# A change to a kernel

A Trainium2 kernel in raw Bass. Each change is traced through the code before it is run; then its result is given, and at the end why.

## The inputs

From the reference program:

~~~python
kernel_name = 'mk_lm_tower_d2_tok_ids1024_r4_1f61da'
~~~

The reference program's inputs, by name, type and shape:

~~~text
x: int32 [8, 256]
L0_tok_head_weight_proj: float32 [256, 256]
L0_tok_head_weight: float32 [256, 5002]
L0_tok_tail_weight_proj_0: float32 [256, 64]
L0_tok_tail_weight_0: float32 [64, 15000]
L0_tok_tail_weight_proj_1: float32 [256, 16]
L0_tok_tail_weight_1: float32 [16, 30000]
L0_attn_Wq: float32 [4, 256, 256]
L0_attn_bq: float32 [4, 256]
L0_attn_Wk: float32 [4, 256, 256]
L0_attn_bk: float32 [4, 256]
L0_attn_Wv: float32 [4, 256, 256]
L0_attn_bv: float32 [4, 256]
L0_attn_Wo: float32 [4, 256, 256]
L0_attn_bo: float32 [4, 256]
L0_attn_ln1_s: float32 [4, 256]
L0_attn_ln1_b: float32 [4, 256]
L0_attn_W1: float32 [4, 256, 1024]
L0_attn_b1: float32 [4, 1024]
L0_attn_W2: float32 [4, 1024, 256]
L0_attn_b2: float32 [4, 256]
L0_attn_ln2_s: float32 [4, 256]
L0_attn_ln2_b: float32 [4, 256]
L0_ffn_Ws1: float32 [256, 128]
L0_ffn_Ws2: float32 [128, 256]
L0_ffn_W1: float32 [8, 256, 128]
L0_ffn_W2: float32 [8, 128, 256]
L0_ffn_Wr: float32 [256, 8]
L1_attn_Wq: float32 [16, 16, 16]
L1_attn_Wp: float32 [256, 256]
L1_attn_bp: float32 [256]
L1_ffn_gate_weight: float32 [64, 256]
L1_ffn_e_bias: float32 [64]
L1_ffn_w1: float32 [64, 128, 256]
L1_ffn_w2: float32 [64, 256, 128]
L1_ffn_w3: float32 [64, 128, 256]
L1_ffn_shared_gate: float32 [256, 256]
L1_ffn_shared_up: float32 [256, 256]
L1_ffn_shared_down: float32 [256, 256]
~~~

## The kernel

This version passes the check below. Parts that the changes do not touch are left out, as marked.

~~~python
import numpy as np
import concourse.bass as bass
from concourse import mybir
from contextlib import ExitStack
F32 = mybir.dt.float32
BF16 = mybir.dt.bfloat16
I32 = mybir.dt.int32
U32 = mybir.dt.uint32
ALU = mybir.AluOpType
ACT = mybir.ActivationFunctionType
AX = mybir.AxisListType
P = 128
# ... lines 13 to 15 left out
NT = T // P
CH = 512
NC = T // CH
# ... lines 19 to 46 left out
def normalise(dve, chain, src, stats, mv, veps, eps, veps_ready, rstd_ready, rstd_count, rstd, dst, carrier):
# ... lines 48 to 55 left out
    dve.tensor_scalar(veps[:, 0:n], mv[:, 0:n, 1], eps, None, ALU.add).then_inc(veps_ready, 1)
    dve.wait_ge(rstd_ready, rstd_count)
    for j in range(n):
        last = dve.tensor_scalar(dst[:, j, :], src[:, j, :], mv[:, j, 0:1], rstd[:, j:j + 1],
                                 ALU.subtract, ALU.mult)
    return last
def embed_phase(nc, ctx0, g, a):
    ctx = ExitStack()
    with nc.cleanup_on_exit(), ctx:
# ... lines 65 to 77 left out
        veps = sb("e_veps", [P, TPC])
        rstd = sb("e_rstd", [P, TPC])
        mhalf = sb("e_mhalf", [P, TPC])
# ... lines 81 to 94 left out
        s_ve = sem("e_veps_ready")
        s_rs = sem("e_rstd_ready")
# ... lines 97 to 113 left out
        def _(pool):
            make_identity(nc, ident, s_id, pool)
            pool.memset(g["ones"][:, :], 1.0)
            pool.memset(mhalf[:, :], -0.5).then_inc(s_mh, 1)
            pool.wait_ge(s_idx, 1)
            pool.wait_ge(s_mh, 1)
            def norm(c):
                pool.wait_ge(s_ve, c + 1)
                pool.tensor_tensor(rstd[:, :], veps[:, :], mhalf[:, :], ALU.pow).then_inc(s_rs, 1)
# ... lines 123 to 136 left out
        def _(dve):
# ... lines 138 to 144 left out
            for c in range(NC):
# ... lines 146 to 149 left out
                normalise(dve, chain, hc, stats, mv, veps, 1e-5, s_ve, s_rs, c + 1, rstd, xn, g["carrier"]).then_inc(s_xn, 1)
        @block.tensor
        def _(pe):
# ... lines 153 to 162 left out
            def xn_transposed(c):
                pe.wait_ge(s_xn, c + 1)
                if c:
                    pe.wait_ge(s_xc, c)
                to_columns(pe, pX, xn, ident).then_inc(s_xt, 1)
            rows_transposed(0)
            for t in range(NT):
# ... lines 170 to 179 left out
                if t % TPC == LATE and t > TPC:
                    xn_transposed(t // TPC - 1)
            xn_transposed(NC - 1)
# ... lines 183 to 203 left out
def normaliser(dve, chain, last_stats, h, stats, mv, veps, eps, veps_ready, rstd_ready, rstd):
# ... lines 205 to 208 left out
    dve.tensor_scalar(veps[:, :], mv[:, :, 1], eps, None, ALU.add).then_inc(veps_ready, 1)
    dve.wait_ge(rstd_ready, 1)
    def rows_scaled(c, dst):
        for j in range(TPC):
            t = c * TPC + j
            last = dve.tensor_scalar(dst[:, j, :], h[:, t, :], mv[:, t, 0:1], rstd[:, t:t + 1], ALU.subtract, ALU.mult)
# ... lines 215 to 230 left out
def blocks_phase(nc, ctx0, g, a):
    ctx = ExitStack()
    with nc.cleanup_on_exit(), ctx:
# ... lines 234 to 270 left out
        veps = sb("b_veps", [P, TPC])
        rstd = sb("b_rstd", [P, TPC])
        mhalf = sb("b_mhalf", [P, TPC])
# ... lines 274 to 294 left out
        s_ve = sem("b_veps_ready")
        s_rs = sem("b_rstd_ready")
# ... lines 297 to 505 left out
        def _(pool):
            pool.memset(mhalf[:, :], -0.5).then_inc(s_mh, 1)
# ... lines 508 to 510 left out
            with pool.Fori(0, ITEMS) as i:
                for j in range(2):
                    pool.wait_ge(s_ve, 2 * i + j + 1)
                    pool.tensor_tensor(rstd[:, :], veps[:, :], mhalf[:, :], ALU.pow).then_inc(s_rs, 1)
# ... lines 515 to 518 left out
        def _(dve):
# ... lines 520 to 522 left out
            def body(s, l):
# ... lines 524 to 533 left out
                if ln1(s):
                    n += 1
                    dve.wait_ge(s_n, 2 * NC * l + n)
                    last = normalise(dve, chain, pN, stats, mv, veps, 1e-6, s_ve, s_rs, 2 * NC * l + n, rstd, xn[0], g["carrier"])
# ... lines 538 to 540 left out
                if ln2(s):
                    n += 1
                    dve.wait_ge(s_n, 2 * NC * l + n)
                    last = normalise(dve, chain, pN, stats, mv, veps, 1e-6, s_ve, s_rs, 2 * NC * l + n, rstd, xn[1], g["carrier"])
# ... lines 545 to 588 left out
def shared0_phase(nc, ctx0, g, a):
    ctx = ExitStack()
    with ctx:
# ... lines 592 to 603 left out
        veps = sb("f_veps", [P, NT])
        rstd = sb("f_rstd", [P, NT])
        mhalf = sb("f_mhalf", [P, NT])
# ... lines 607 to 625 left out
        s_ve = sem("f_veps_ready")
        s_rs = sem("f_rstd_ready")
# ... lines 628 to 641 left out
        s_c = sem("f_count_done")
# ... lines 643 to 649 left out
        def _(pe):
# ... lines 651 to 654 left out
            def xn_transposed(c):
                pe.wait_ge(s_xn, c + 1)
                if c:
                    pe.wait_ge(s_x, c)
                to_columns(pe, pR, xn, ident).then_inc(s_r, 1)
            xn_transposed(0)
            for c in range(NC):
# ... lines 662 to 676 left out
                if c + 1 < NC:
                    xn_transposed(c + 1)
# ... lines 679 to 685 left out
            pe.matmul(pL[:, 0:1], g["ones"][:, :], most[:, :], start=True, stop=True).then_inc(s_c, 1)
        @block.scalar
        def _(act):
            def x_copied(c):
                act.wait_ge(s_r, c + 1)
                for k in range(KD):
                    last = act.activation(XT[:, k, c * CH:(c + 1) * CH], pR[k][:, :], ACT.Copy)
                last.then_inc(s_x, 1)
            x_copied(0)
            for c in range(NC):
# ... lines 696 to 699 left out
                if c + 1 < NC:
                    x_copied(c + 1)
# ... lines 702 to 704 left out
        def _(pool):
            pool.memset(mhalf[:, :], -0.5).then_inc(s_mh, 1)
            pool.wait_ge(s_mh, 1)
            pool.wait_ge(s_ve, 1)
            pool.tensor_tensor(rstd[:, :], veps[:, :], mhalf[:, :], ALU.pow).then_inc(s_rs, 1)
        @block.vector
        def _(dve):
# ... lines 712 to 719 left out
            rows_scaled = normaliser(dve, chain, last, h, stats, mv, veps, 1e-5, s_ve, s_rs, rstd)
# ... lines 721 to 745 left out
            dve.wait_ge(s_c, 1)
# ... lines 747 to 810 left out
            with dve.If(any_routed > 0):
                dve.sem_inc(s_ha, 1)
                with dve.Fori(0, EXPERTS0) as e:
                    dve.tensor_copy(pe_col[:, :], prob[:, :, bass.ds(e, 1)]).then_inc(s_pr, 1)
                    dve.wait_ge(s_pr, e + 1)
                    for c in range(NC):
                        dve.wait_ge(s_re, NC * e + c + 1)
                        dve.tensor_tensor(act2[:, :], relu[:, :], relu[:, :], ALU.mult).then_inc(s_sq, 1)
                        dve.wait_ge(s_d, NC * e + c + 2)
                        for j in range(TPC):
                            t = c * TPC + j
                            last = dve.scalar_tensor_tensor(h[:, t, :], pD[:, j, :], pe_col[:, t:t + 1], h[:, t, :],
                                                            ALU.mult, ALU.add)
                        last.then_inc(s_ha, 1)
                        dve.wait_ge(s_ha, NC * e + c + 2)
                dve.nop()
HEADS = 16
DH = 16
SEQS = T // SEQ
SPLIT = 3
LEFT = (0, 0, 1, 1, 0, 2, 1, 2)
RIGHT = (0, 1, 0, 1, 2, 0, 2, 1)
QUAD = 4
HW = P // QUAD
PACKS = 3
def queries_phase(nc, ctx0, g, a):
    ctx = ExitStack()
    with ctx:
        def sb(name, shape, dt=F32):
            return ctx.enter_context(nc.sbuf_tensor(name, shape, dt))
        def pb(name, shape, dt=F32):
            return ctx.enter_context(nc.psum_tensor(name, shape, dt))
        def sem(name):
            return ctx.enter_context(nc.semaphore(name))
        ident, h, qn = g["ident"], g["h"], g["qn"]
        wq = sb("q_wq", [P, KD, P])
        stats = sb("q_stats", [P, NT, 6])
        mv = sb("q_mv", [P, NT, 2])
        veps = sb("q_veps", [P, NT])
        rstd = sb("q_rstd", [P, NT])
        mhalf = sb("q_mhalf", [P, NT])
        xn = sb("q_xn", [P, 2, TPC, D])
        xT = sb("q_xT", [P, 2, KD, CH])
        part = sb("q_part", [P, 2, SPLIT, KD, CH], BF16)
        rest = sb("q_rest", [P, KD, CH])
        pR = [pb(f"q_pR{i}", [P, CH]) for i in range(KD)]
        pQ = [pb(f"q_pQ{i}", [P, CH]) for i in range(KD)]
        pN = [pb(f"q_pN{i}", [P, 2, D]) for i in range(2)]
        s_z = sem("q_weights_zeroed")
        s_w = sem("q_weights_loaded")
        s_c = sem("q_constants_made")
        s_dve = sem("q_dve_steps")
        s_ve = sem("q_veps_ready")
        s_rs = sem("q_rstd_ready")
        s_xn = sem("q_xn_ready")
        s_r = sem("q_xn_transposed")
        s_x = sem("q_xT_ready")
        s_q = sem("q_projected")
        s_n = sem("q_rows_projected")
        s_p1 = sem("q_part1_ready")
        s_r1 = sem("q_rest_ready")
        s_p2 = sem("q_part2_ready")
        s_p3 = sem("q_part3_ready")
        s_ne = sem("q_rows_ready")
        s_st = [sem(f"q_parts{i}_stored") for i in range(2)]
        block = ctx.enter_context(nc.Block())
        @block.sync
        def _(sp):
            sp.wait_ge(s_z, 1)
            for hd in range(HEADS):
                p0 = hd % 8 * DH
                sp.dma_start(wq[p0:p0 + DH, hd // 8, p0:p0 + DH], a["wq1"][hd]).then_inc(s_w, 16)
            for c in range(NC):
                sp.wait_ge(s_p3, c + 1)
                for i in range(SPLIT):
                    sp.dma_start(g["qparts"][i].rearrange("(k p) t -> p k t", p=P)[:, :, c * CH:(c + 1) * CH],
                                 part[:, c % 2, i, :, :]).then_inc(s_st[c % 2], 16)
            for i in range(2):
                sp.wait_ge(s_st[i], 16 * SPLIT * NC // 2)
        @block.gpsimd
# ... lines 891 to 904 stand in the diff
            pe.wait_ge(s_w, 16 * HEADS)
            def xn_transposed(c):
                pe.wait_ge(s_xn, c + 1)
                if c:
                    pe.wait_ge(s_x, c)
# ... lines 910 to 917 stand in the diff
                for k in range(KD):
                    last = pe.matmul(pQ[k][:, :], wq[:, k, :], xT[:, c % 2, k, :], start=True, stop=True)
                last.then_inc(s_q, 1)
                if c:
                    pe.wait_ge(s_ne, c)
                for j in range(TPC):
                    for k in range(KD):
# ... lines 925 to 930 stand in the diff
                act.wait_ge(s_r, c + 1)
                if c >= 2:
                    act.wait_ge(s_n, c - 1)
                for k in range(KD):
                    last = act.activation(xT[:, c % 2, k, :], pR[k][:, :], ACT.Copy)
# ... lines 936 to 943 stand in the diff
                for k in range(KD):
                    last = act.activation(part[:, c % 2, 0, k, :], pQ[k][:, :], ACT.Copy)
# ... lines 946 to 951 stand in the diff
            dve.tensor_copy(g["ident_b"][:, :], ident[:, :]).then_inc(s_dve, 1)
            chain.n += 1
            for t in range(NT):
                last = dve.bn_stats(stats[:, t, :], h[:, t, :])
            rows_scaled = normaliser(dve, chain, last, h, stats, mv, veps, 1e-5, s_ve, s_rs, rstd)
            rows_scaled(0, xn[:, 0, :, :]).then_inc(s_xn, 1)
            for c in range(NC):
                if c + 1 < NC:
                    if c >= 1:
                        dve.wait_ge(s_r, c)
                    rows_scaled(c + 1, xn[:, (c + 1) % 2, :, :]).then_inc(s_xn, 1)
                dve.wait_ge(s_p1, c + 1)
                if c:
                    dve.wait_ge(s_p3, c)
                for k in range(KD):
                    last = dve.tensor_tensor(rest[:, k, :], pQ[k][:, :], part[:, c % 2, 0, k, :], ALU.subtract)
                last.then_inc(s_r1, 1)
                dve.wait_ge(s_n, c + 1)
                for i in range(2):
                    last = dve.tensor_copy(qn[:, c * TPC + 2 * i:c * TPC + 2 * i + 2, :, :],
                                           pN[i][:, :, :].rearrange("p a (h d) -> p a h d", d=DH))
                last.then_inc(s_ne, 1)
                dve.wait_ge(s_p2, c + 1)
                dve.wait_ge(s_r1, c + 1)
                dve.tensor_tensor(part[:, c % 2, 2, :, :], rest[:, :, :], part[:, c % 2, 1, :, :], ALU.subtract).then_inc(s_p3, 1)
            dve.wait_ge(s_ne, NC)
def attention_phase(nc, ctx0, g, a):
    ctx = ExitStack()
    with ctx:
        def sb(name, shape, dt=F32):
            return ctx.enter_context(nc.sbuf_tensor(name, shape, dt))
        def pb(name, shape, dt=F32):
            return ctx.enter_context(nc.psum_tensor(name, shape, dt))
        def sem(name):
            return ctx.enter_context(nc.semaphore(name))
        ident, h, qn, sel = g["ident"], g["h"], g["qn"], g["sel"]
        NTS = SEQ // P
        QUADS = HEADS // QUAD
        wp = sb("a_wp", [P, KD, D])
        bp = sb("a_bp", [1, D])
        one = sb("a_one", [1, P])
        left = sb("a_left", [P, PACKS, HEADS, SEQ], BF16)
        right = sb("a_right", [P, PACKS, HEADS, SEQ], BF16)
        qs = sb("a_qs", [P, PACKS, NTS, HEADS, HW])
        nmax = sb("a_nmax", [P, NTS, HEADS])
        nrest = sb("a_nrest", [P, NTS, HEADS])
        npart = sb("a_npart", [P, NTS, P], BF16)
        nT = sb("a_nT", [P, PACKS, SEQ], BF16)
        ET = sb("a_ET", [P, 4, NTS, SEQ])
        OT = sb("a_OT", [P, 2, SEQ])
        rrec = sb("a_rrec", [P, QUADS, NTS, QUAD])
        y = sb("a_y", [P, NTS, D])
        yT = sb("a_yT", [P, KD, SEQ])
        pA = [pb(f"a_pA{i}", [P, NTS, SEQ]) for i in range(2)]
        pB = [pb(f"a_pB{i}", [P, NTS, SEQ]) for i in range(2)]
        pO = [pb(f"a_pO{i}", [P, SEQ]) for i in range(2)]
        pR = pb("a_pR", [P, NTS, P])
        pC = pb("a_pC", [P, KD, SEQ])
        pM = pC[:, 0, :].bitcast(BF16)[:, 0:SEQ]
        pH = pC[:, :, :].rearrange("p k t -> p (k t)").rearrange("p (n d) -> p n d", d=D)
        s_w = sem("a_weights_loaded")
        s_one = sem("a_constants_made")
        s_pk = [sem(f"a_packs{i}_loaded") for i in range(PACKS)]
        s_qs = sem("a_qs_ready")
        s_s = sem("a_scores_done")
        s_m = sem("a_max_ready")
        s_nr = sem("a_max_parts_ready")
        s_sp = sem("a_max_rest_ready")
        s_nt = sem("a_max_transposed")
        s_nte = sem("a_maxT_ready")
        s_b = sem("a_shifted_done")
        s_e = sem("a_exp_ready")
        s_o = sem("a_heads_done")
        s_ot = sem("a_quad_copied")
        s_r = sem("a_quad_transposed")
        s_rr = sem("a_sums_inverted")
        s_y = sem("a_y_ready")
        s_yt = sem("a_y_transposed")
        s_yte = sem("a_yT_ready")
        s_p = sem("a_projected")
# ... lines 1032 to 1177 left out
                    if hd in (5, 9, 13):
                        quad_copied(i, l, hd // QUAD - 1)
                    if i and hd == 1:
                        quad_copied(i - 1, l, QUADS - 1)
                    if i and hd == 6:
                        y_copied(i - 1, l)
                if i < SEQS - 1:
                    maxima_copied(i + 1, l)
            maxima_copied(0, 0)
            sequences(act, body)
            quad_copied(SEQS - 1, 0, QUADS - 1)
            y_copied(SEQS - 1, 0)
        @block.vector
        def _(dve):
            def maximum(i, l, hd):
                dve.wait_ge(s_s, HEADS * (PACKS * l + i) + hd + 1)
                dve.tensor_reduce(nmax[:, :, hd], pA[hd % 2][:, :, :], AX.X, ALU.max, negate=True).then_inc(s_m, 1)
            def split(i, l):
                n = PACKS * l + i
                dve.wait_ge(s_m, HEADS * (n + 1))
                if i:
                    dve.wait_ge(s_nt, n)
                dve.tensor_copy(npart[:, :, 0:HEADS], nmax[:, :, :]).then_inc(s_nr, 1)
                dve.wait_ge(s_nr, 3 * n + 1)
                dve.tensor_tensor(nrest[:, :, :], nmax[:, :, :], npart[:, :, 0:HEADS], ALU.subtract).then_inc(s_sp, 1)
                dve.wait_ge(s_sp, n + 1)
                dve.tensor_copy(npart[:, :, HEADS:2 * HEADS], nrest[:, :, :]).then_inc(s_nr, 1)
                dve.wait_ge(s_nr, 3 * n + 2)
                dve.tensor_tensor(npart[:, :, 2 * HEADS:SPLIT * HEADS], nrest[:, :, :], npart[:, :, HEADS:2 * HEADS], ALU.subtract)\
                    .then_inc(s_nr, 1)
            def divide(i, l, k):
                n = QUADS * (PACKS * l + i) + k
                quad = pR[:, :, :].rearrange("p t (g c) -> p t g c", c=HW)
                dve.wait_ge(s_r, n + 3)
                dve.reciprocal(rrec[:, k, :, :], quad[:, :, :, DH]).then_inc(s_rr, 1)
                dve.wait_ge(s_rr, n + 1)
                if k == 0 and i:
                    dve.wait_ge(s_yt, PACKS * l + i)
                dve.tensor_tensor(y[:, :, k * QUAD * DH:(k + 1) * QUAD * DH].rearrange("p t (g d) -> p t g d", d=DH),
                                  quad[:, :, :, 0:DH], rrec[:, k, :, :].unsqueeze(3).to_broadcast([P, NTS, QUAD, DH]), ALU.mult)\
                    .then_inc(s_y, 1)
            def add(i, l):
                n = PACKS * l + i
                dve.wait_ge(s_p, n + 1)
                rows = h[:, NTS * i:NTS * (i + 1), :] if isinstance(l, int) else h[:, bass.ds(NTS * n, NTS), :]
                dve.tensor_tensor(rows, rows, pH[:, :, :], ALU.add).then_inc(s_h, 1)
            def body(i, l):
                for hd in range(HEADS):
                    if i < SEQS - 1 and hd < HEADS - 1:
                        if hd == 0:
                            maximum(i + 1, l, 0)
                        maximum(i + 1, l, hd + 1)
                        if hd == HEADS - 2:
                            split(i + 1, l)
                    if hd in (7, 11, 15):
                        divide(i, l, hd // QUAD - 1)
                    if i and hd == 3:
                        divide(i - 1, l, QUADS - 1)
                    if i and hd == 9:
                        add(i - 1, l)
            dve.wait_ge(s_one, 4)
            dve.sem_inc(s_y, 1)
            for i in range(2):
                dve.sem_inc(s_r, 1)
            for i in range(4):
                dve.sem_inc(s_o, 1)
            for hd in range(HEADS):
                maximum(0, 0, hd)
            split(0, 0)
            sequences(dve, body)
            divide(SEQS - 1, 0, QUADS - 1)
            add(SEQS - 1, 0)
            dve.wait_ge(s_h, SEQS)
NEXP = 64
TOPK = 8
CAP = 256
NG = 8
TG = 4
EPG = NEXP // NG
ROUTE_SCALE = 2.5
# ... lines 1258 to 1264 stand in the diff
def router_phase(nc, ctx0, g, a):
    ctx = ExitStack()
    with ctx:
        def sb(name, shape, dt=F32):
            return ctx.enter_context(nc.sbuf_tensor(name, shape, dt))
        def pb(name, shape, dt=F32):
            return ctx.enter_context(nc.psum_tensor(name, shape, dt))
        def sem(name):
            return ctx.enter_context(nc.semaphore(name))
        ident, h, idx, ones_b, before = (g[n] for n in ("ident", "h", "idx", "ones_b", "before"))
        gate = sb("m_gate", [P, KD, NEXP])
        sgate = sb("m_sgate", [P, KD, KS * P])
        sup = sb("m_sup", [P, KD, KS * P])
        sdown = sb("m_sdown", [P, KS, D])
        ebias = sb("m_ebias", [P, NEXP])
        hc = sb("m_hc", [P, TPC, D])
        stats = sb("m_stats", [P, NT, 6])
        mv = sb("m_mv", [P, NT, 2])
        veps = sb("m_veps", [P, NT])
        rstd = sb("m_rstd", [P, NT])
        mhalf = sb("m_mhalf", [P, NT])
        mvc = sb("m_mvc", [P, TPC, 2])
        rstdc = sb("m_rstdc", [P, TPC])
        xn = sb("m_xn", [P, TPC, D])
        xT = sb("m_xT", [P, KD, CH])
        lower = sb("m_lower", [P, NG, NG])
        first_i = sb("m_first_i", [P, NEXP], I32)
        first = sb("m_first", [P, NEXP])
        tok_i = sb("m_tok_i", [P, NT], I32)
        tok = sb("m_tok", [P, NT])
        zeros = sb("m_zeros", [P, ST])
        score = sb("m_score", [P, TPC, NEXP])
        sfc = sb("m_sfc", [P, TPC, NEXP])
        top2 = sb("m_top2", [P, TPC * NG, 8])
        gs = sb("m_gs", [P, TPC, NG])
        gt = sb("m_gt", [P, TPC, NG * NG])
        eq = sb("m_eq", [P, TPC, NG * NG])
        eql = sb("m_eql", [P, TPC, NG * NG])
        rank = sb("m_rank", [P, TPC * NG])
        keep = sb("m_keep", [P, TPC * NG])
        kept = sb("m_kept", [P, TPC, NEXP])
        cand = sb("m_cand", [P, TPC, NEXP])
        v8 = sb("m_v8", [P, TPC, 8])
        rest = sb("m_rest", [P, TPC, NEXP])
        M = sb("m_M", [P, TPC, NEXP])
        Mb = sb("m_Mb", [P, TPC, NEXP], BF16)
        w = sb("m_w", [P, TPC, NEXP])
        wsum = sb("m_wsum", [P, TPC])
        wsum2 = sb("m_wsum2", [P, TPC])
        wrec = sb("m_wrec", [P, TPC])
        wfull = sb("m_wfull", [P, TPC, NEXP])
        valid = sb("m_valid", [P, TPC, NEXP])
        slot = sb("m_slot", [P, TPC, NEXP])
        slot1 = sb("m_slot1", [P, TPC, NEXP])
        wv = sb("m_wv", [P, TPC, NEXP])
        s8 = sb("m_s8", [P, TPC, TOPK])
        v8b = sb("m_v8b", [P, TPC * TOPK], BF16)
        kall = sb("m_kall", [1, NT + 1])
        kcnt = sb("m_kcnt", [1, TPC])
        some = sb("m_some", [1, TPC, TOPK])
        mch = sb("m_mch", [P, NEXP])
        cum = [sb("m_cum", [P, NEXP]), g["taken"][:, 0:NEXP]]
        sg = sb("m_sg", [P, KS, CH])
        sgg = sb("m_sgg", [P, KS, CH])
        hid = sb("m_hid", [P, KS, CH])
        pR = [pb(f"m_pR{i}", [P, CH]) for i in range(KD)]
        pGF = pb("m_pGF", [P, 2, TPC, NEXP])
        pG = pGF[:, 0, :, :]
        pF = pGF[:, 1, 0, 0:TPC * TOPK]
        pP = pb("m_pP", [P, TPC, NEXP])
        pA = [pb(f"m_pA{i}", [P, CH]) for i in range(2 * KS)]
        s_w = sem("m_weights_loaded")
        s_z = sem("m_zeros_made")
        s_zd = sem("m_list_zeroed")
        s_c = sem("m_constants_made")
        s_cc = sem("m_constants_cast")
        s_dve = sem("m_dve_steps")
        s_ve = sem("m_veps_ready")
        s_rs = sem("m_rstd_ready")
        s_xn = sem("m_xn_ready")
# ... lines 1345 to 1385 left out
        def _(pool):
            pool.memset(zeros[:, :], 0.0).then_inc(s_z, 1)
            pool.memset(mhalf[:, :], -0.5).then_inc(s_c, 1)
            pool.memset(ones_b[:, :], 1.0).then_inc(s_c, 1)
            pool.memset(before[:, :], 1.0).then_inc(s_c, 1)
            pool.memset(lower[:, :, :], 1.0).then_inc(s_c, 1)
            pool.wait_ge(s_c, 4)
            pool.affine_select(out=before[:, :], in_=before[:, :], compare_op=ALU.is_gt, fill=0.0, base=0,
                               pattern=[[1, P]], channel_multiplier=-1).then_inc(s_c, 1)
            pool.affine_select(out=lower[:, :, :], in_=lower[:, :, :], compare_op=ALU.is_gt, fill=0.0, base=0,
                               pattern=[[1, NG], [-1, NG]], channel_multiplier=0).then_inc(s_c, 1)
            pool.iota(first_i[:, :], [[CAP, NEXP]], base=1, channel_multiplier=0).then_inc(s_c, 1)
            pool.iota(tok_i[:, :], [[P, NT]], base=0, channel_multiplier=1).then_inc(s_c, 1)
            pool.wait_ge(s_zd, 16)
            pool.wait_ge(s_cc, 2)
            pool.wait_ge(s_ve, 1)
            pool.tensor_tensor(rstd[:, :], veps[:, :], mhalf[:, :], ALU.pow).then_inc(s_rs, 1)
            for t in range(NT):
# ... lines 1404 to 1406 left out
                def scatter(q):
                    for k in range(q * KSTEP, (q + 1) * KSTEP):
# ... lines 1409 to 1418 left out
            total = pool.value_load(g["kwait"][0:1, NT:NT + 1], min_val=NT * 16 * KSTEP, max_val=NT * 16 * TOPK)
            pool.wait_ge(s_sl, total)
        @block.tensor
        def _(pe):
            pe.wait_ge(s_c, 8)
# ... lines 1424 to 1484 left out
        def _(dve):
            dve.wait_ge(s_c, 8)
# ... lines 1487 to 1501 left out
            dve.tensor_scalar(veps[:, :], mv[:, :, 1], 1e-5, None, ALU.add).then_inc(s_ve, 1)
            dve.wait_ge(s_rs, 1)
            XLINKS, LINKS = 1, 25
            def rows_normalised(l, chain):
                dve.tensor_copy(mvc[:, :, :], mv[:, bass.ds(l * TPC, TPC), :])
                dve.tensor_copy(rstdc[:, :], rstd[:, bass.ds(l * TPC, TPC)])
# ... lines 1508 to 1519 left out
            def body(l, opening, last_chunk):
# ... lines 1521 to 1579 left out
                link(dve.tensor_reduce(kcnt[:, :], some[:, :, :].rearrange("o t (q s) -> o t q s", s=KSTEP)[:, :, :, 0], AX.X, ALU.add))
                link(dve.tensor_scalar(kcnt[:, :], kcnt[:, :], 1.0, None, ALU.max))
                dve.tensor_scalar(kall[:, bass.ds(l * TPC, TPC)], kcnt[:, :], 16.0 * KSTEP, None, ALU.mult)
# ... lines 1583 to 1614 left out
def experts_phase(nc, ctx0, g, a):
    ctx = ExitStack()
    with ctx:
# ... lines 1618 to 1623 left out
        ident, taken, ones_b, before = g["ident"], g["taken"], g["ones_b"], g["before"]
# ... lines 1625 to 1658 left out
        s_c = sem("x_chosen_counted")
# ... lines 1660 to 1725 left out
        def _(pe):
            pe.matmul(pX[0][:, 0:P], taken[:, :], ones_b[:, :], start=True, stop=True).then_inc(s_c, 1)
# ... lines 1728 to 1796 left out
        def _(dve):
# ... lines 1798 to 1803 left out
            dve.wait_ge(s_c, 1)
# ... lines 1805 to 1830 left out
def combine_phase(nc, ctx0, g, a, out):
    ctx = ExitStack()
    with ctx:
# ... lines 1834 to 1849 left out
        def _(pool):
            for t in range(NT):
# ... lines 1852 to 1855 left out
                def gather(q):
                    for k in range(q * KSTEP, (q + 1) * KSTEP):
# ... lines 1858 to 1886 left out
        def _(act):
            for t in range(NT):
                gathered = act.value_load(g["kwait"][0:1, t:t + 1], min_val=16 * KSTEP, max_val=NT // RINGX * 16 * TOPK)
# ... lines 1890 to 1912 left out
    g["before"] = ctx.enter_context(nc.sbuf_tensor("before", [P, P], BF16))
# ... lines 1914 to 1975 left out
~~~

## The check

Each version is built for the chip and then run in the instruction-level simulator with its race detector on. The run must end, and the outputs must be finite and agree with the reference within bounds. A version can fail by a data race, a semaphore race, a deadlock, NaN or inf, wrong values, a read of memory that it has not written, or a refusal by the build. The simulator fills memory that was never written with NaN and refuses most reads of bytes that still belong to an earlier tile. The race detector takes semaphore waits and drains, with what follows from them, as order. Queue order serves between TensorE's matmuls and transposes, except in the row-tile case below; on another engine it does not order a compute instruction's write after an earlier compute instruction's read, whatever the distance. It also counts as data races, when nothing orders them, two engines on one PSUM bank and 32-partition quadrant, reads included; two matmuls from different row tiles of one tiling mode into one bank and quadrant; and two Pool instructions in which different Q7 cores both read or both write the same 16 partitions, the cores being counted from each operand's start partition. A wait on an engine's compute instruction covers its earlier compute instructions. Most reads of SBUF or PSUM bytes last written under another tensor's name are refused, padding included.

## Change 1, to the kernel above

~~~diff
--- before.py
+++ after.py
@@ -891,14 +891,14 @@
         def _(pool):
             pool.memset(wq[:, :, :], 0.0).then_inc(s_z, 1)
             pool.memset(mhalf[:, :], -0.5).then_inc(s_c, 1)
+            pool.wait_ge(s_ve, 1)
+            pool.tensor_tensor(rstd[:, :], veps[:, :], mhalf[:, :], ALU.pow).then_inc(s_rs, 1)
             sel = g["sel"]
             pool.memset(sel[:, :, :], 0.0).then_inc(s_c, 1)
             for i in range(SPLIT):
                 pool.wait_ge(s_c, 2 + i)
                 pool.affine_select(out=sel[:, :, :], in_=sel[:, :, :], compare_op=ALU.not_equal, fill=1.0,
                                    base=-HEADS * i, pattern=[[-1, HEADS], [0, P]], channel_multiplier=1).then_inc(s_c, 1)
-            pool.wait_ge(s_ve, 1)
-            pool.tensor_tensor(rstd[:, :], veps[:, :], mhalf[:, :], ALU.pow).then_inc(s_rs, 1)
             pool.wait_ge(s_c, 2 + SPLIT)
         @block.tensor
         def _(pe):
@@ -910,8 +910,6 @@
                 to_columns(pe, pR, xn[:, c % 2, :, :], ident).then_inc(s_r, 1)
             xn_transposed(0)
             for c in range(NC):
-                if c + 1 < NC:
-                    xn_transposed(c + 1)
                 pe.wait_ge(s_x, c + 1)
                 if c:
                     pe.wait_ge(s_r1, c)
@@ -925,6 +923,8 @@
                         last = pe.matmul(pN[j // 2][:, j % 2, k * P:(k + 1) * P], xT[:, c % 2, k, j * P:(j + 1) * P], wq[:, k, :],
                                          start=True, stop=True)
                 last.then_inc(s_n, 1)
+                if c + 1 < NC:
+                    xn_transposed(c + 1)
         @block.scalar
         def _(act):
             def x_copied(c):
@@ -936,8 +936,6 @@
                 last.then_inc(s_x, 1)
             x_copied(0)
             for c in range(NC):
-                if c + 1 < NC:
-                    x_copied(c + 1)
                 act.wait_ge(s_q, c + 1)
                 if c >= 2:
                     act.wait_ge(s_st[c % 2], 16 * SPLIT * (c // 2))
@@ -946,6 +944,8 @@
                 last.then_inc(s_p1, 1)
                 act.wait_ge(s_r1, c + 1)
                 act.activation(part[:, c % 2, 1, :, :], rest[:, :, :], ACT.Copy).then_inc(s_p2, 1)
+                if c + 1 < NC:
+                    x_copied(c + 1)
         @block.vector
         def _(dve):
             chain = Chain(dve, s_dve)
@@ -1258,7 +1258,7 @@
 SLOTS = NEXP * CAP
 ST = SLOTS // P
 SPE = CAP // P
-KSTEP = 2
+KSTEP = 1
 KSTEPS = TOPK // KSTEP
 KS = 2
 HID = 128
~~~

### Trace

1. The hunks, in order.
 - Queries, Pool: `wait_ge(s_ve, 1)` and the `pow` (reads `veps`, `mhalf`; writes `rstd`; increments `s_rs`) move from after the three `affine_select`s to before the `sel` memset.
 - Queries, PE: `xn_transposed(c + 1)` (banks `pR`, buffer `xn`, semaphores `s_xn`, `s_x`, `s_r`) moves from the head of trip c to after `s_n`.
 - Queries, ACT: `x_copied(c + 1)` (`pR` to `xT`, `s_x`) moves from the head of the trip to after `s_p2`.
 - Router constant: `KSTEP` goes from 2 to 1, so `KSTEPS` goes from 4 to 8.

2. Pool, before the change. `pool.memset(mhalf[:, :], -0.5).then_inc(s_c, 1)` gives `s_c` one increment and the `sel` memset the second. The loop then waits for `s_c` at 2, 3 and 4. Reaching 2 at i = 0 takes both memsets, so `mhalf` was complete before the `pow` read it.

3. Pool, after the change. The queue is now: memset `wq` (`s_z`), memset `mhalf` (`s_c`), wait `s_ve` >= 1, `pow` reading `mhalf[:, :]`. The first `wait_ge(s_c, 2 + i)` comes later. Does `s_ve` carry the order instead? Its increment is in `normaliser`: `dve.tensor_scalar(veps[:, :], mv[:, :, 1], eps, None, ALU.add).then_inc(veps_ready, 1)`.

4. What precedes that on DVE: `chain = Chain(dve, s_dve)`, the `ident_b` copy, NT `bn_stats` on `h`, then the aggregation in left-out lines 205 to 208. The call passes `chain, last, h, stats, mv, veps, 1e-5, s_ve, s_rs, rstd`; neither `s_c` nor `s_z` is among them. The only other semaphore it gets is the DVE chain's. So `s_ve` reaching 1 says nothing about Pool's `mhalf` memset.

5. Could queue order on Pool suffice? Both operands start at partition 0, so each Q7 core reads partitions it wrote itself. The Trainium skill's GPSIMD page warns about partitions of a different core, which is not this case; it gives no completion guarantee for the same core that a checker would honour. The check's own terms decide: waits and drains are order, and queue order serves between TensorE's matmuls and transposes, except in the row-tile case. No wait on `s_c` and no drain stands between the memset's write and the `pow`'s read of `mhalf`. In `shared0_phase` the same pair has `pool.wait_ge(s_mh, 1)` between, and in the router `pool.wait_ge(s_c, 4)`. This is an unordered read after write on every schedule.

6. Rest of the Pool block. `sel` memset is still ordered before the first `affine_select` by `s_c` >= 2, and each select by 3 and 4. The final wait is for 5: two memsets plus three selects. `veps` is covered by `s_ve`. These close.

7. PE and ACT progress. c = 0: transpose 0 gives `s_r` = 1, ACT copies and sets `s_x` = 1, PE projects (`s_q` = 1, `s_n` = 1), then transpose 1 needs `s_xn` 2 and `s_x` 1. DVE issues `rows_scaled(1)` before waiting on `s_p1`, so `s_xn` 2 arrives. ACT does `s_p1`, waits `s_r1` 1, which DVE gives after `s_p1`, then `s_p2`, then copy 1 on `s_r` 2. Middle c: PE waits `s_x` c+1, `s_r1` c, `s_ne` c; all come from DVE and ACT work of trip c-1 that needs only `s_n` c. The last trip skips both moved calls, and DVE's last waits need only that trip's values. No cycle.

8. Buffers there. Is `xT` slot (c+1)%2 overwritten too soon? For copy c+1 the argument is c+1, and `act.wait_ge(s_n, c - 1)` becomes `s_n` >= c, covering projection c-1, its last reader. `pR` is rewritten after `s_x` = c+1. `pQ` is guarded by `s_r1`, itself after `s_p1`; `pN` by `s_ne`. `xn` slot (c+1)%2 is rewritten after `s_r` >= c, which covers transpose c-1. These accesses remain ordered.

9. `KSTEP` = 1. `rearrange("o t (q s) -> o t q s", s=KSTEP)[:, :, :, 0]` now sums all 8 slots, `kall` scales by 16, and minima become NT*16 and 16; the maxima use `TOPK`. The printed counts agree: one DMA of 16 per step. The conditional bodies in 1404 to 1418 and 1858 to 1886 are left out, so their guards cannot be judged.

10. Ranking. The `mhalf` write-to-read pair in the queries phase is unordered on every schedule and comes before the router is reached. Nothing else printed fails. Forecast: the detector reports a data race between Pool's `mhalf` memset and the moved `pow`.

Verdict before the run: it fails with a data race (chance of passing: 9 in 100).

### Result

The version failed with a data race.

~~~text
RaceCondition: Single-core race (core 0)
READ(q_mhalf) without proper synchronization with prior op WRITE(q_mhalf) which is Pool instruction #115, but this READ is only synchronized with Pool instructions through #113.
Prior Instruction I-4125 :  PL Memset out=[dt.float32@q_mhalf_set:[[16, 128], [1, 16]]] mode=Const constant=3204448256  update:S[q_constants_made]++1
Current Instruction I-4127 :  PL TensorTensor wait:S[q_veps_ready]>=1 out=[dt.float32@q_rstd_set:[[16, 128], [1, 16]]] in=[dt.float32@q_veps_set:[[16, 128], [1, 16]], dt.float32@q_mhalf_set:[[16, 128], [1, 16]]] op=AluOpType.pow  update:S[q_rstd_ready]++1
~~~

## Trying a fix

Step 5 of the trace found this: Pool's memset of `mhalf` is instruction #115, while the `pow` is synchronised with Pool only through #113 and carries just `q_veps_ready` >= 1. A repair needs the memset's own completion, `s_c` at 1, before the moved `pow`.

~~~diff
--- before.py
+++ after.py
@@ -892,4 +892,5 @@
             pool.memset(wq[:, :, :], 0.0).then_inc(s_z, 1)
             pool.memset(mhalf[:, :], -0.5).then_inc(s_c, 1)
+            pool.wait_ge(s_c, 1)
             pool.wait_ge(s_ve, 1)
             pool.tensor_tensor(rstd[:, :], veps[:, :], mhalf[:, :], ALU.pow).then_inc(s_rs, 1)
~~~

The first increment of `s_c` comes from the `mhalf` memset, and the `sel` memset's increment is issued after the new wait, so 1 can only mean that memset. No count changes and no cycle arises, since the memset waits for nothing. The moved PE and ACT calls keep their buffer guards. What remains is `KSTEP = 1`: the left-out scatter and gather bodies run later and could hide a second fault, though the printed counts agree. Chance of passing: 84 in 100.

The patched version passed the check.

The run confirms that `pool.wait_ge(s_c, 1)` orders the `mhalf` memset before the `pow`, and that no other fault shows in the simulator; the patched version was not run on a chip. The patch cures the fault and gives up no part of the change. The moved PE and ACT calls and `KSTEP = 1` passed together, so none is proven alone.

## Why change 1 failed

The rule, from the check's text, is that Pool's queue order does not order a read after an earlier write: a wait or a drain has to.

Before the move, the loop's first `pool.wait_ge(s_c, 2 + i)` stood ahead of the `pow`, and its value 2 took both memsets.

On a chip, likely no harm: each Q7 core reads what it wrote, and the Trainium skill's GPSIMD page limits the stale-read hazard to another core's partitions.

The trace in hindsight. Steps 3 to 5 decided it, and step 2 rightly found the old protection. Step 7 is loose where it says that the trip c-1 work needs only `s_n` c: the copy that raises `s_x` to c+1 also waits for `s_r` c+1, which PE gives after `s_n` c, so there is still no cycle. The recounts hold: the final `s_c` wait is 2 + 3 = 5, copy c+1 waits for `s_n` >= c, and `KSTEP` 1 sums 8 slots. Step 4 rested partly on left-out lines in `normaliser`; the message shows that they supply no order for `mhalf`. Step 9 left the scatter and gather bodies open. The patched version keeps `KSTEP = 1` and the moved PE and ACT calls and passes, which settles those doubts for the simulator.

To carry over. When an instruction on an engine other than TensorE moves ahead of a wait, check whether that wait also ordered an earlier write on the same engine that the moved instruction reads, and whether a remaining wait or drain still orders the read after that write.
